# A change to a kernel

A Trainium2 kernel in Tile for eight cores. Each change is traced through the code before it is run; then its result is given, and at the end why.

## The inputs

From the reference program:

~~~python
kernel_name = 'mk_hybrid_d1_jaxref_r8_71bbf6'
~~~

The reference program's inputs, by name, type and shape, before any split over the cores:

~~~text
L0_attn_a_in_features: bfloat16 [8, 512, 128]
L0_attn_a_w_q: bfloat16 [1024, 128]
L0_attn_a_w_k: bfloat16 [1024, 128]
L0_attn_a_w_v: bfloat16 [1024, 128]
L0_attn_a_w_o: bfloat16 [128, 1024]
L0_attn_b_Wq: bfloat16 [16, 128, 64]
L0_attn_b_Wk: bfloat16 [16, 128, 64]
L0_attn_b_Wv: bfloat16 [16, 128, 64]
L0_attn_b_Wo: bfloat16 [1024, 128]
L0_attn_b_gamma: bfloat16 [128]
L0_attn_b_beta: bfloat16 [128]
L0_ffn_Win: bfloat16 [128, 64]
L0_ffn_bin_: bfloat16 [64]
L0_ffn_W1: bfloat16 [64, 16]
L0_ffn_b1: bfloat16 [64, 16]
L0_ffn_W2: bfloat16 [64, 16]
L0_ffn_b2: bfloat16 [64]
L0_ffn_Wout: bfloat16 [64, 128]
L0_ffn_bout: bfloat16 [128]
~~~

## The kernel

This version passes the check below.

~~~python
from concourse import bass, mybir
F32 = mybir.dt.float32
BF16 = mybir.dt.bfloat16
ACT = mybir.ActivationFunctionType
ALU = mybir.AluOpType
def input_shard_spec():
    return {"L0_attn_a_in_features": (("core_a", "core_b", "hbm"), None, None)}
def kernel(tc, ins, outs):
    nc = tc.nc
    x_in = ins["L0_attn_a_in_features"]
    out = outs[0]
    with (
        tc.sbuf_pool(name="const", bufs=1) as cp,
        tc.sbuf_pool(name="work", bufs=1) as wp,
        tc.psum_pool(name="ps", bufs=1) as pp,
    ):
        def mm_tile(shape, dt=F32, name="mm"):
            return pp.tile(shape, dt, tag="mm", bufs=2, name=name)
        x0 = cp.tile([128, 4, 128], BF16, name="x0")
        nc.sync.dma_start(out=x0[:], in_=x_in[0].rearrange("(t p) d -> p t d", p=128))
        wqa = cp.tile([128, 8, 128], BF16, name="wqa")
        wka = cp.tile([128, 8, 128], BF16, name="wka")
        wva = cp.tile([128, 8, 128], BF16, name="wva")
        woa = cp.tile([128, 1024], BF16, name="woa")
        nc.scalar.dma_start(out=wqa[:], in_=ins["L0_attn_a_w_q"][:, :].rearrange("(p c) i -> p c i", p=128))
        nc.sync.dma_start(out=wka[:], in_=ins["L0_attn_a_w_k"][:, :].rearrange("(p c) i -> p c i", p=128))
        nc.scalar.dma_start(out=wva[:], in_=ins["L0_attn_a_w_v"][:, :].rearrange("(p c) i -> p c i", p=128))
        nc.sync.dma_start(out=woa[:], in_=ins["L0_attn_a_w_o"][:, :])
        wqb = cp.tile([128, 16, 64], BF16, name="wqb")
        wkb = cp.tile([128, 16, 64], BF16, name="wkb")
        wvb = cp.tile([128, 16, 64], BF16, name="wvb")
        wob = cp.tile([128, 8, 128], BF16, name="wob")
        win = cp.tile([128, 2, 64], BF16, name="win")
        binf = cp.tile([128, 1], BF16, name="binf")
        w1 = cp.tile([128, 8], BF16, name="w1")
        b1 = cp.tile([128, 8], BF16, name="b1")
        w2 = cp.tile([128, 8], BF16, name="w2")
        w2f = cp.tile([64, 16], BF16, name="w2f")
        b1f = cp.tile([64, 16], BF16, name="b1f")
        b2 = cp.tile([64, 1], BF16, name="b2")
        wout = cp.tile([128, 128], BF16, name="wout")
        woutb = cp.tile([65, 128], BF16, name="woutb")
        gam = cp.tile([128, 128], BF16, name="gam")
        bet = cp.tile([128, 128], BF16, name="bet")
        i = ins
        g = nc.gpsimd
        for k in range(2):
            nc.scalar.dma_start(out=win[:, k, :], in_=i["L0_ffn_Win"][:, :])
            hs = slice(64 * k, 64 * k + 64)
            nc.scalar.dma_start(out=wout[hs, :], in_=i["L0_ffn_Wout"][:, :])
            nc.scalar.dma_start(out=w1[hs, :], in_=i["L0_ffn_W1"][:, 8 * k : 8 * k + 8])
            nc.scalar.dma_start(out=b1[hs, :], in_=i["L0_ffn_b1"][:, 8 * k : 8 * k + 8])
            nc.scalar.dma_start(out=w2[hs, :], in_=i["L0_ffn_W2"][:, 8 * k : 8 * k + 8])
            nc.scalar.dma_start(out=binf[hs, :], in_=i["L0_ffn_bin_"][:].unsqueeze(1))
        nc.sync.dma_start(out=w2f[:], in_=i["L0_ffn_W2"][:, :])
        nc.sync.dma_start(out=b1f[:], in_=i["L0_ffn_b1"][:, :])
        nc.sync.dma_start(out=b2[:], in_=i["L0_ffn_b2"][:].unsqueeze(1))
        nc.sync.dma_start(out=woutb[0:64, :], in_=i["L0_ffn_Wout"][:, :])
        nc.sync.dma_start(out=woutb[64:65, :], in_=i["L0_ffn_bout"][:].unsqueeze(0))
        nc.sync.dma_start(out=wqb[:], in_=i["L0_attn_b_Wq"][:, :, :].rearrange("h d e -> d h e"))
        nc.sync.dma_start(out=wkb[:], in_=i["L0_attn_b_Wk"][:, :, :].rearrange("h d e -> d h e"))
        nc.sync.dma_start(out=wvb[:], in_=i["L0_attn_b_Wv"][:, :, :].rearrange("h d e -> d h e"))
        nc.sync.dma_start(out=wob[:], in_=i["L0_attn_b_Wo"][:, :].rearrange("(c p) d -> p c d", p=128))
        nc.sync.dma_start(out=gam[:], in_=i["L0_attn_b_gamma"][:].partition_broadcast(128))
        nc.sync.dma_start(out=bet[:], in_=i["L0_attn_b_beta"][:].partition_broadcast(128))
        ident = cp.tile([128, 128], BF16, name="ident")
        nc.vector.memset(ident[:], 1.0)
        g.affine_select(ident[:], ident[:], pattern=[[1, 128]], compare_op=ALU.is_equal, fill=0.0, base=0, channel_multiplier=-1)
        mhalf = cp.tile([128, 4], F32, name="mhalf")
        nc.vector.memset(mhalf[:], -0.5)
        def rstd_of(var, eps, n, name):
            ve = wp.tile([128, n], F32, name=f"ve_{name}")
            rs = wp.tile([128, n], F32, name=f"rs_{name}")
            nc.vector.tensor_scalar_add(ve[:], var, eps)
            g.tensor_tensor(rs[:], ve[:], mhalf[:, :n], ALU.pow)
            return rs
        def layernorm_T(x, ts, xnT, name, xn_keep=None):
            n = len(ts)
            st = wp.tile([128, n, 6], F32, name=f"st_{name}")
            mv = wp.tile([128, n, 2], F32, name=f"mv_{name}")
            for j, t in enumerate(ts):
                nc.vector.bn_stats(st[:, j, :], x[:, t, :])
                nc.vector.bn_aggr(mv[:, j, :], st[:, j, :])
            rs = rstd_of(mv[:, :, 1], 1e-5, n, name)
            xn = xn_keep if xn_keep is not None else wp.tile([128, 4, 128], BF16, name=f"xn_{name}")
            for j, t in enumerate(ts):
                nc.vector.tensor_scalar(xn[:, t, :], x[:, t, :], mv[:, j, 0:1], rs[:, j : j + 1], ALU.subtract, ALU.mult)
            pt = mm_tile([128, n, 128], BF16, name=f"pt_{name}")
            for j, t in enumerate(ts):
                nc.tensor.transpose(pt[:, j, :], xn[:, t, :], ident[:])
            nc.any.tensor_copy(xnT[:, ts[0] * 128 : (ts[-1] + 1) * 128].rearrange("p (t q) -> p t q", q=128), pt[:])
            return xn
        amat = cp.tile([128, 128], BF16, name="amat")
        bmat = cp.tile([128, 128], BF16, name="bmat")
        pa = mm_tile([128, 128], name="pa")
        for c in range(8):
            nc.tensor.matmul(pa[:], lhsT=wqa[:, c, :], rhs=wka[:, c, :], start=c == 0, stop=c == 7)
        nc.any.tensor_copy(amat[:], pa[:])
        woT = cp.tile([128, 8, 128], BF16, name="woT")
        pw = mm_tile([128, 8, 128], BF16, name="pw")
        wov = woa[:].rearrange("o (p c) -> o p c", c=8)
        for c in range(8):
            nc.tensor.transpose(pw[:, c, :], wov[:, :, c], ident[:])
        nc.any.tensor_copy(woT[:], pw[:])
        pb = mm_tile([128, 128], name="pb")
        for c in range(8):
            nc.tensor.matmul(pb[:], lhsT=wva[:, c, :], rhs=woT[:, c, :], start=c == 0, stop=c == 7)
        nc.any.tensor_copy(bmat[:], pb[:])
        xnT1 = cp.tile([128, 512], BF16, name="xnT1")
        layernorm_T(x0, [0, 1, 2, 3], xnT1, "l1")
        tq = cp.tile([128, 512], BF16, name="tq")
        ptq = mm_tile([128, 512], name="ptq")
        nc.tensor.matmul(ptq[:], lhsT=amat[:], rhs=xnT1[:], start=True, stop=True)
        nc.any.tensor_copy(tq[:], ptq[:])
        vb = cp.tile([128, 4, 132], BF16, name="vb")
        nc.vector.memset(vb[:, :, 128:129], 1.0)
        pvb = mm_tile([128, 4, 128], name="pvb")
        for t in range(4):
            nc.tensor.matmul(pvb[:, t, :], lhsT=xnT1[:, t * 128 : t * 128 + 128], rhs=bmat[:], start=True, stop=True)
        nc.any.tensor_copy(vb[:, :, 0:128], pvb[:])
        x1 = cp.tile([128, 4, 128], F32, name="x1")
        lsum = cp.tile([128, 68], F32, name="lsum")
        pe_tiles = []
        for kt in range(4):
            w = 512 - kt * 128
            ps = pp.tile([128, 1024], F32, tag="S", bufs=2, name="s_a")
            nc.tensor.matmul(ps[:, :w], lhsT=xnT1[:, kt * 128 : kt * 128 + 128], rhs=tq[:, kt * 128 :], start=True, stop=True)
            pe = wp.tile([128, w], BF16, name=f"pa_{kt}")
            nc.scalar.activation(pe[:], ps[:, :w], ACT.Exp, scale=1.0 / 32.0)
            g.affine_select(pe[:, 0:128], pe[:, 0:128], pattern=[[1, 128]], compare_op=ALU.is_ge, fill=0.0, base=0, channel_multiplier=-1)
            pe_tiles.append(pe)
        for t in range(4):
            po = pp.tile([128, 455], F32, tag="pv", bufs=2, name="po_a")
            for kt in range(t + 1):
                nc.tensor.matmul(po[:, 0:129], lhsT=pe_tiles[kt][:, (t - kt) * 128 : (t - kt) * 128 + 128], rhs=vb[:, kt, 0:129], start=kt == 0, stop=kt == t)
            nc.vector.reciprocal(lsum[:, 64 + t : 65 + t], po[:, 128:129])
            nc.vector.scalar_tensor_tensor(x1[:, t, :], po[:, 0:128], lsum[:, 64 + t : 65 + t], x0[:, t, :], ALU.mult, ALU.add)
        nb1 = cp.tile([128, 8], F32, name="nb1")
        g.tensor_scalar(nb1[:], b1[:], -1.0, None, ALU.mult)
        w1s = cp.tile([128, 8], F32, name="w1s")
        g.tensor_copy(w1s[:], w1[:])
        w2s = cp.tile([128, 8], F32, name="w2s")
        g.tensor_copy(w2s[:], w2[:])
        w2o = cp.tile([128, 8, 128], BF16, name="w2o")
        for c in range(8):
            g.tensor_scalar(w2o[:, c, :], wout[:], w2s[:, c : c + 1], None, ALU.mult)
        tmp16 = cp.tile([64, 16], F32, name="tmp16")
        g.tensor_tensor(tmp16[:], w2f[:], b1f[:], ALU.mult)
        gs = cp.tile([64, 1], F32, name="gs")
        nc.vector.reduce_sum(gs[:], tmp16[:], axis=mybir.AxisListType.X)
        g0 = cp.tile([65, 128], BF16, name="g0")
        nc.vector.memset(g0[:], 1.0)
        nc.vector.tensor_scalar(g0[0:64, :], g0[0:64, :], gs[:], b2[:], ALU.mult, ALU.add) if False else None
        gs2 = cp.tile([64, 1], F32, name="gs2")
        nc.vector.tensor_tensor(gs2[:], gs[:], b2[:], ALU.add)
        nc.vector.tensor_scalar(g0[0:64, :], g0[0:64, :], gs2[:], None, ALU.mult)
        pcb = mm_tile([128, 128], name="pcb")
        nc.tensor.matmul(pcb[:], lhsT=g0[:], rhs=woutb[:], start=True, stop=True)
        cb = cp.tile([128, 128], F32, name="cb")
        nc.any.tensor_copy(cb[:], pcb[:])
        def ffn(x, xnT, ts, dst, name):
            n = len(ts)
            w = n * 128
            cols = slice(ts[0] * 128, ts[0] * 128 + w)
            xc = wp.tile([128, n, 128], F32, name=f"xc_{name}")
            for j, t in enumerate(ts):
                g.tensor_tensor(xc[:, j, :], x[:, t, :], cb[:], ALU.add)
            ps = mm_tile([128, w], name=f"ps_{name}")
            nc.tensor.matmul(ps[:], lhsT=win[:].rearrange("p k m -> p (k m)"), rhs=xnT[:, cols], start=True, stop=True)
            s = wp.tile([128, w], BF16, name=f"s_{name}")
            nc.vector.tensor_scalar(s[:], ps[:], binf[:], None, ALU.add)
            h = wp.tile([128, 8, w], BF16, name=f"h_{name}")
            for c in range(8):
                nc.vector.tensor_scalar(h[:, c, :], s[:], w1s[:, c : c + 1], nb1[:, c : c + 1], ALU.mult, ALU.max)
            po = mm_tile([128, n, 128], name=f"pf_{name}")
            for j in range(n):
                for c in range(8):
                    nc.tensor.matmul(po[:, j, :], lhsT=h[:, c, j * 128 : j * 128 + 128], rhs=w2o[:, c, :], start=c == 0, stop=c == 7)
            nc.vector.tensor_tensor(dst[:, ts[0] : ts[0] + n, :], po[:], xc[:], ALU.add)
        xnT2 = cp.tile([128, 512], BF16, name="xnT2")
        x2 = cp.tile([128, 4, 128], F32, name="x2")
        for hh, ts in enumerate(([0, 1], [2, 3])):
            layernorm_T(x1, ts, xnT2, f"l2_{hh}")
            ffn(x1, xnT2, ts, x2, f"f1_{hh}")
        wqT = cp.tile([128, 8, 128], BF16, name="wqT")
        wkT = cp.tile([128, 8, 128], BF16, name="wkT")
        for src, dst in ((wqb, wqT), (wkb, wkT)):
            pw = mm_tile([128, 8, 128], BF16, name="pwqk")
            for c in range(8):
                nc.tensor.transpose(pw[:, c, :], src[:, 2 * c : 2 * c + 2, :].rearrange("p h e -> p (h e)"), ident[:])
            nc.any.tensor_copy(dst[:], pw[:])
        ah = cp.tile([128, 16, 128], BF16, name="ah")
        for q4 in range(2):
            for par in range(2):
                pah = mm_tile([128, 4, 128], name="pah")
                r = slice(64 * par, 64 * par + 64)
                for c in range(4):
                    nc.tensor.matmul(pah[:, c, :], lhsT=wqT[r, q4 * 4 + c, :], rhs=wkT[r, q4 * 4 + c, :], start=True, stop=True)
                nc.any.tensor_copy(ah[:].rearrange("p (a c b) j -> p a c b j", a=2, b=2)[:, q4, :, par, :], pah[:])
        xn3 = cp.tile([128, 4, 128], BF16, name="xn3")
        xnT3 = cp.tile([128, 512], BF16, name="xnT3")
        va = cp.tile([128, 4, 16, 65], BF16, name="va")
        nc.vector.memset(va[:, :, :, 64:65], 1.0)
        x2b = cp.tile([128, 4, 128], F32, name="x2b")
        x3 = cp.tile([128, 4, 128], F32, name="x3")
        xnT4 = cp.tile([128, 512], BF16, name="xnT4")
        x4 = cp.tile([128, 4, 128], BF16, name="x4")
        PVG = [(0, 6), (6, 11), (11, 16)]
        def attn_b(t):
            layernorm_T(x2, [t], xnT3, f"l3_{t}", xn_keep=xn3)
            g.tensor_tensor(x2b[:, t, :], x2[:, t, :], bet[:], ALU.add)
            qc = slice(t * 128, t * 128 + 128)
            th = wp.tile([128, 16, 128], BF16, name="th", bufs=2)
            for q4 in range(4):
                pth = mm_tile([128, 4, 128], name="pth")
                for c in range(4):
                    nc.tensor.matmul(pth[:, c, :], lhsT=ah[:, q4 * 4 + c, :], rhs=xnT3[:, qc], start=True, stop=True)
                nc.any.tensor_copy(th[:, q4 * 4 : q4 * 4 + 4, :], pth[:])
            for hf in range(2):
                pv = mm_tile([128, 8, 64], name="pvv")
                nc.tensor.matmul(pv[:].rearrange("p h e -> p (h e)"), lhsT=xnT3[:, qc], rhs=wvb[:, hf * 8 : hf * 8 + 8, :].rearrange("p h e -> p (h e)"), start=True, stop=True)
                nc.any.tensor_copy(va[:, t, hf * 8 : hf * 8 + 8, 0:64], pv[:])
            blocks = [(q4, kt) for q4 in range(4) for kt in range(t, -1, -1)]
            pexp = wp.tile([128, 16, 512], BF16, name="pexp", bufs=2)
            loc = {}
            for b0 in range(0, len(blocks), 2):
                ps = pp.tile([128, 1024], F32, tag="S", bufs=2, name="s_b")
                for u in range(2):
                    q4, kt = blocks[b0 + u]
                    loc[(q4, kt)] = b0 + u
                    nc.tensor.matmul(ps[:, u * 512 : u * 512 + 512], lhsT=xnT3[:, kt * 128 : kt * 128 + 128], rhs=th[:, q4 * 4 : q4 * 4 + 4, :].rearrange("p h q -> p (h q)"), start=True, stop=True)
                nc.scalar.activation(pexp[:, b0 : b0 + 2, :].rearrange("p a q -> p (a q)"), ps[:], ACT.Exp, scale=0.125)
                for u in range(2):
                    q4, kt = blocks[b0 + u]
                    if kt == t:
                        dg = pexp[:, b0 + u, :].rearrange("p (h q) -> p h q", q=128)
                        g.affine_select(dg, dg, pattern=[[0, 4], [1, 128]], compare_op=ALU.is_ge, fill=0.0, base=0, channel_multiplier=-1)
            ctx = wp.tile([128, 16, 64], BF16, name="ctx", bufs=2)
            for (h0, h1) in PVG:
                n = h1 - h0
                po = pp.tile([128, 455], F32, tag="pv", bufs=2, name="po_b")
                for h in range(h0, h1):
                    for kt in range(t + 1):
                        nc.tensor.matmul(po[:, (h - h0) * 65 : (h - h0) * 65 + 65], lhsT=pexp[:, loc[(h // 4, kt)], (h % 4) * 128 : (h % 4) * 128 + 128], rhs=va[:, kt, h, :], start=kt == 0, stop=kt == t)
                pv3 = po[:, 0 : n * 65].rearrange("p (h e) -> p h e", e=65)
                rl = lsum[:, t * 16 + h0 : t * 16 + h1]
                nc.vector.reciprocal(rl, pv3[:, :, 64])
                nc.vector.tensor_tensor(ctx[:, h0:h1, :], pv3[:, :, 0:64], rl.unsqueeze(2).to_broadcast([128, n, 64]), ALU.mult)
            ctxT = wp.tile([128, 8, 128], BF16, name="ctxT", bufs=2)
            pct = mm_tile([128, 8, 128], BF16, name="pct")
            for c in range(8):
                nc.tensor.transpose(pct[:, c, :], ctx[:, 2 * c : 2 * c + 2, :].rearrange("p h e -> p (h e)"), ident[:])
            nc.any.tensor_copy(ctxT[:], pct[:])
            py = mm_tile([128, 128], name="py")
            for c in range(8):
                nc.tensor.matmul(py[:], lhsT=ctxT[:, c, :], rhs=wob[:, c, :], start=c == 0, stop=c == 7)
            y = wp.tile([128, 128], F32, name="y", bufs=2)
            nc.vector.tensor_tensor(y[:], py[:], xn3[:, t, :], ALU.add)
            st = wp.tile([128, 6], F32, name="sty", bufs=2)
            mv = wp.tile([128, 2], F32, name="mvy", bufs=2)
            nc.vector.bn_stats(st[:], y[:])
            nc.vector.bn_aggr(mv[:], st[:])
            rs = rstd_of(mv[:, 1:2], 1e-3, 1, f"y{t}")
            yg = wp.tile([128, 128], F32, name="yg", bufs=2)
            nc.vector.scalar_tensor_tensor(yg[:], y[:], mv[:, 0:1], gam[:], ALU.subtract, ALU.mult)
            nc.vector.scalar_tensor_tensor(x3[:, t, :], yg[:], rs[:], x2b[:, t, :], ALU.mult, ALU.add)
            layernorm_T(x3, [t], xnT4, f"l4_{t}")
            ffn(x3, xnT4, [t], x4, f"f2_{t}")
        for t in range(4):
            attn_b(t)
            every = wp.tile([128, 8, 128], BF16, name=f"every{t}")
            mine = x4[:, t, :]
            with tc.collective(replica_groups=[list(range(8))], shared_outs=[every[:]], sems=1) as cc:
                (recv,) = cc.sems
                cc.remote_dma_broadcast_einops(every[:], mine, remote_sem=recv, repeat="R p f -> S p R f")
                cc.wait_inc(recv, 16, acquire=[every[:]])
            nc.sync.dma_start(out=out[:, t * 128 : t * 128 + 128, :].rearrange("b p d -> p b d"), in_=every[:])
~~~

## The check

Each version is built for the chip and then run in the instruction-level simulator with its race detector on. The run must end, and the outputs must be finite and agree with the reference within bounds. A version can fail by a data race, a semaphore race, a deadlock, NaN or inf, wrong values, a read of memory that it has not written, or a refusal by the build. The simulator fills memory that was never written with NaN and refuses most reads of bytes that still belong to an earlier tile. Tile gives a tile its slot at its first write; tiles of one tag take their slots in the order in which the code first writes them, while other ready work may be reordered; a deadlock over slots is found when the kernel is built.

## Change 1, to the kernel above

~~~diff
--- before.py
+++ after.py
@@ -4,7 +4,7 @@
 ACT = mybir.ActivationFunctionType
 ALU = mybir.AluOpType
 def input_shard_spec():
-    return {"L0_attn_a_in_features": (("core_a", "core_b", "hbm"), None, None)}
+    return {}
 def kernel(tc, ins, outs):
     nc = tc.nc
     x_in = ins["L0_attn_a_in_features"]
@@ -16,58 +16,56 @@
     ):
         def mm_tile(shape, dt=F32, name="mm"):
             return pp.tile(shape, dt, tag="mm", bufs=2, name=name)
+        ff = lambda n: ins["L0_ffn_" + n]
+        g = nc.gpsimd
         x0 = cp.tile([128, 4, 128], BF16, name="x0")
-        nc.sync.dma_start(out=x0[:], in_=x_in[0].rearrange("(t p) d -> p t d", p=128))
+        pid = nc.sync.partition_id()
+        nc.sync.dma_start(out=x0[:], in_=x_in[bass.ds(pid, 1), :, :].rearrange("b (t p) d -> p (b t) d", p=128))
         wqa = cp.tile([128, 8, 128], BF16, name="wqa")
         wka = cp.tile([128, 8, 128], BF16, name="wka")
         wva = cp.tile([128, 8, 128], BF16, name="wva")
         woa = cp.tile([128, 1024], BF16, name="woa")
         nc.scalar.dma_start(out=wqa[:], in_=ins["L0_attn_a_w_q"][:, :].rearrange("(p c) i -> p c i", p=128))
         nc.sync.dma_start(out=wka[:], in_=ins["L0_attn_a_w_k"][:, :].rearrange("(p c) i -> p c i", p=128))
-        nc.scalar.dma_start(out=wva[:], in_=ins["L0_attn_a_w_v"][:, :].rearrange("(p c) i -> p c i", p=128))
-        nc.sync.dma_start(out=woa[:], in_=ins["L0_attn_a_w_o"][:, :])
+        nc.scalar.dma_start(out=woa[:], in_=ins["L0_attn_a_w_o"][:, :])
+        nc.sync.dma_start(out=wva[:], in_=ins["L0_attn_a_w_v"][:, :].rearrange("(p c) i -> p c i", p=128))
+        win = cp.tile([128, 2, 64], BF16, name="win")
+        wout = cp.tile([128, 128], BF16, name="wout")
+        w1 = cp.tile([128, 8], BF16, name="w1")
+        b1 = cp.tile([128, 8], BF16, name="b1")
+        w2 = cp.tile([128, 8], BF16, name="w2")
+        binf = cp.tile([128, 1], BF16, name="binf")
+        b2 = cp.tile([128, 1], BF16, name="b2")
+        bout = cp.tile([1, 128], BF16, name="bout")
+        nc.sync.dma_start(out=win[:], in_=ff("Win")[:, :].unsqueeze(1).to_broadcast([128, 2, 64]))
+        for tl, nm in ((w1, "W1"), (b1, "b1"), (w2, "W2")):
+            for k in range(2):
+                g.dma_start(out=tl[64 * k : 64 * k + 64, :], in_=ff(nm)[:, 8 * k : 8 * k + 8])
+        for k in range(2):
+            hs = slice(64 * k, 64 * k + 64)
+            nc.scalar.dma_start(out=wout[hs, :], in_=ff("Wout")[:, :])
+            nc.scalar.dma_start(out=binf[hs, :], in_=ff("bin_")[:].unsqueeze(1))
+            nc.scalar.dma_start(out=b2[hs, :], in_=ff("b2")[:].unsqueeze(1))
+        nc.scalar.dma_start(out=bout[:], in_=ff("bout")[:].unsqueeze(0))
         wqb = cp.tile([128, 16, 64], BF16, name="wqb")
         wkb = cp.tile([128, 16, 64], BF16, name="wkb")
         wvb = cp.tile([128, 16, 64], BF16, name="wvb")
         wob = cp.tile([128, 8, 128], BF16, name="wob")
-        win = cp.tile([128, 2, 64], BF16, name="win")
-        binf = cp.tile([128, 1], BF16, name="binf")
-        w1 = cp.tile([128, 8], BF16, name="w1")
-        b1 = cp.tile([128, 8], BF16, name="b1")
-        w2 = cp.tile([128, 8], BF16, name="w2")
-        w2f = cp.tile([64, 16], BF16, name="w2f")
-        b1f = cp.tile([64, 16], BF16, name="b1f")
-        b2 = cp.tile([64, 1], BF16, name="b2")
-        wout = cp.tile([128, 128], BF16, name="wout")
-        woutb = cp.tile([65, 128], BF16, name="woutb")
         gam = cp.tile([128, 128], BF16, name="gam")
         bet = cp.tile([128, 128], BF16, name="bet")
-        i = ins
-        g = nc.gpsimd
-        for k in range(2):
-            nc.scalar.dma_start(out=win[:, k, :], in_=i["L0_ffn_Win"][:, :])
-            hs = slice(64 * k, 64 * k + 64)
-            nc.scalar.dma_start(out=wout[hs, :], in_=i["L0_ffn_Wout"][:, :])
-            nc.scalar.dma_start(out=w1[hs, :], in_=i["L0_ffn_W1"][:, 8 * k : 8 * k + 8])
-            nc.scalar.dma_start(out=b1[hs, :], in_=i["L0_ffn_b1"][:, 8 * k : 8 * k + 8])
-            nc.scalar.dma_start(out=w2[hs, :], in_=i["L0_ffn_W2"][:, 8 * k : 8 * k + 8])
-            nc.scalar.dma_start(out=binf[hs, :], in_=i["L0_ffn_bin_"][:].unsqueeze(1))
-        nc.sync.dma_start(out=w2f[:], in_=i["L0_ffn_W2"][:, :])
-        nc.sync.dma_start(out=b1f[:], in_=i["L0_ffn_b1"][:, :])
-        nc.sync.dma_start(out=b2[:], in_=i["L0_ffn_b2"][:].unsqueeze(1))
-        nc.sync.dma_start(out=woutb[0:64, :], in_=i["L0_ffn_Wout"][:, :])
-        nc.sync.dma_start(out=woutb[64:65, :], in_=i["L0_ffn_bout"][:].unsqueeze(0))
-        nc.sync.dma_start(out=wqb[:], in_=i["L0_attn_b_Wq"][:, :, :].rearrange("h d e -> d h e"))
-        nc.sync.dma_start(out=wkb[:], in_=i["L0_attn_b_Wk"][:, :, :].rearrange("h d e -> d h e"))
-        nc.sync.dma_start(out=wvb[:], in_=i["L0_attn_b_Wv"][:, :, :].rearrange("h d e -> d h e"))
-        nc.sync.dma_start(out=wob[:], in_=i["L0_attn_b_Wo"][:, :].rearrange("(c p) d -> p c d", p=128))
-        nc.sync.dma_start(out=gam[:], in_=i["L0_attn_b_gamma"][:].partition_broadcast(128))
-        nc.sync.dma_start(out=bet[:], in_=i["L0_attn_b_beta"][:].partition_broadcast(128))
+        nc.sync.dma_start(out=wqb[:], in_=ins["L0_attn_b_Wq"][:, :, :].rearrange("h d e -> d h e"))
+        nc.sync.dma_start(out=wkb[:], in_=ins["L0_attn_b_Wk"][:, :, :].rearrange("h d e -> d h e"))
+        nc.sync.dma_start(out=wvb[:], in_=ins["L0_attn_b_Wv"][:, :, :].rearrange("h d e -> d h e"))
+        nc.sync.dma_start(out=wob[:], in_=ins["L0_attn_b_Wo"][:, :].rearrange("(c p) d -> p c d", p=128))
+        nc.sync.dma_start(out=gam[:], in_=ins["L0_attn_b_gamma"][:].partition_broadcast(128))
+        nc.sync.dma_start(out=bet[:], in_=ins["L0_attn_b_beta"][:].partition_broadcast(128))
         ident = cp.tile([128, 128], BF16, name="ident")
         nc.vector.memset(ident[:], 1.0)
         g.affine_select(ident[:], ident[:], pattern=[[1, 128]], compare_op=ALU.is_equal, fill=0.0, base=0, channel_multiplier=-1)
         mhalf = cp.tile([128, 4], F32, name="mhalf")
         nc.vector.memset(mhalf[:], -0.5)
+        warm = cp.tile([128, 4], F32, name="warm")
+        nc.scalar.activation(warm[:], mhalf[:], ACT.Exp)
         def rstd_of(var, eps, n, name):
             ve = wp.tile([128, n], F32, name=f"ve_{name}")
             rs = wp.tile([128, n], F32, name=f"rs_{name}")
@@ -88,76 +86,48 @@
             pt = mm_tile([128, n, 128], BF16, name=f"pt_{name}")
             for j, t in enumerate(ts):
                 nc.tensor.transpose(pt[:, j, :], xn[:, t, :], ident[:])
-            nc.any.tensor_copy(xnT[:, ts[0] * 128 : (ts[-1] + 1) * 128].rearrange("p (t q) -> p t q", q=128), pt[:])
+            nc.vector.tensor_copy(xnT[:, ts[0] * 128 : (ts[-1] + 1) * 128].rearrange("p (t q) -> p t q", q=128), pt[:])
             return xn
         amat = cp.tile([128, 128], BF16, name="amat")
         bmat = cp.tile([128, 128], BF16, name="bmat")
         pa = mm_tile([128, 128], name="pa")
         for c in range(8):
             nc.tensor.matmul(pa[:], lhsT=wqa[:, c, :], rhs=wka[:, c, :], start=c == 0, stop=c == 7)
-        nc.any.tensor_copy(amat[:], pa[:])
+        nc.scalar.copy(amat[:], pa[:])
         woT = cp.tile([128, 8, 128], BF16, name="woT")
         pw = mm_tile([128, 8, 128], BF16, name="pw")
         wov = woa[:].rearrange("o (p c) -> o p c", c=8)
         for c in range(8):
             nc.tensor.transpose(pw[:, c, :], wov[:, :, c], ident[:])
-        nc.any.tensor_copy(woT[:], pw[:])
+        nc.scalar.copy(woT[:], pw[:])
         pb = mm_tile([128, 128], name="pb")
         for c in range(8):
             nc.tensor.matmul(pb[:], lhsT=wva[:, c, :], rhs=woT[:, c, :], start=c == 0, stop=c == 7)
-        nc.any.tensor_copy(bmat[:], pb[:])
-        xnT1 = cp.tile([128, 512], BF16, name="xnT1")
-        layernorm_T(x0, [0, 1, 2, 3], xnT1, "l1")
-        tq = cp.tile([128, 512], BF16, name="tq")
-        ptq = mm_tile([128, 512], name="ptq")
-        nc.tensor.matmul(ptq[:], lhsT=amat[:], rhs=xnT1[:], start=True, stop=True)
-        nc.any.tensor_copy(tq[:], ptq[:])
-        vb = cp.tile([128, 4, 132], BF16, name="vb")
-        nc.vector.memset(vb[:, :, 128:129], 1.0)
-        pvb = mm_tile([128, 4, 128], name="pvb")
-        for t in range(4):
-            nc.tensor.matmul(pvb[:, t, :], lhsT=xnT1[:, t * 128 : t * 128 + 128], rhs=bmat[:], start=True, stop=True)
-        nc.any.tensor_copy(vb[:, :, 0:128], pvb[:])
-        x1 = cp.tile([128, 4, 128], F32, name="x1")
-        lsum = cp.tile([128, 68], F32, name="lsum")
-        pe_tiles = []
-        for kt in range(4):
-            w = 512 - kt * 128
-            ps = pp.tile([128, 1024], F32, tag="S", bufs=2, name="s_a")
-            nc.tensor.matmul(ps[:, :w], lhsT=xnT1[:, kt * 128 : kt * 128 + 128], rhs=tq[:, kt * 128 :], start=True, stop=True)
-            pe = wp.tile([128, w], BF16, name=f"pa_{kt}")
-            nc.scalar.activation(pe[:], ps[:, :w], ACT.Exp, scale=1.0 / 32.0)
-            g.affine_select(pe[:, 0:128], pe[:, 0:128], pattern=[[1, 128]], compare_op=ALU.is_ge, fill=0.0, base=0, channel_multiplier=-1)
-            pe_tiles.append(pe)
-        for t in range(4):
-            po = pp.tile([128, 455], F32, tag="pv", bufs=2, name="po_a")
-            for kt in range(t + 1):
-                nc.tensor.matmul(po[:, 0:129], lhsT=pe_tiles[kt][:, (t - kt) * 128 : (t - kt) * 128 + 128], rhs=vb[:, kt, 0:129], start=kt == 0, stop=kt == t)
-            nc.vector.reciprocal(lsum[:, 64 + t : 65 + t], po[:, 128:129])
-            nc.vector.scalar_tensor_tensor(x1[:, t, :], po[:, 0:128], lsum[:, 64 + t : 65 + t], x0[:, t, :], ALU.mult, ALU.add)
+        nc.scalar.copy(bmat[:], pb[:])
         nb1 = cp.tile([128, 8], F32, name="nb1")
         g.tensor_scalar(nb1[:], b1[:], -1.0, None, ALU.mult)
         w1s = cp.tile([128, 8], F32, name="w1s")
         g.tensor_copy(w1s[:], w1[:])
         w2s = cp.tile([128, 8], F32, name="w2s")
         g.tensor_copy(w2s[:], w2[:])
+        tmp8 = cp.tile([128, 8], F32, name="tmp8")
+        g.tensor_tensor(tmp8[:], w2s[:], b1[:], ALU.mult)
         w2o = cp.tile([128, 8, 128], BF16, name="w2o")
-        for c in range(8):
-            g.tensor_scalar(w2o[:, c, :], wout[:], w2s[:, c : c + 1], None, ALU.mult)
-        tmp16 = cp.tile([64, 16], F32, name="tmp16")
-        g.tensor_tensor(tmp16[:], w2f[:], b1f[:], ALU.mult)
-        gs = cp.tile([64, 1], F32, name="gs")
-        nc.vector.reduce_sum(gs[:], tmp16[:], axis=mybir.AxisListType.X)
-        g0 = cp.tile([65, 128], BF16, name="g0")
-        nc.vector.memset(g0[:], 1.0)
-        nc.vector.tensor_scalar(g0[0:64, :], g0[0:64, :], gs[:], b2[:], ALU.mult, ALU.add) if False else None
-        gs2 = cp.tile([64, 1], F32, name="gs2")
-        nc.vector.tensor_tensor(gs2[:], gs[:], b2[:], ALU.add)
-        nc.vector.tensor_scalar(g0[0:64, :], g0[0:64, :], gs2[:], None, ALU.mult)
-        pcb = mm_tile([128, 128], name="pcb")
-        nc.tensor.matmul(pcb[:], lhsT=g0[:], rhs=woutb[:], start=True, stop=True)
+        g.tensor_tensor(w2o[:], wout[:].unsqueeze(1).to_broadcast([128, 8, 128]), w2s[:].unsqueeze(2).to_broadcast([128, 8, 128]), ALU.mult)
         cb = cp.tile([128, 128], F32, name="cb")
-        nc.any.tensor_copy(cb[:], pcb[:])
+        def ffn_const():
+            gs = cp.tile([128, 1], F32, name="gs")
+            nc.vector.reduce_sum(gs[:], tmp8[:], axis=mybir.AxisListType.X)
+            gs2 = cp.tile([128, 1], F32, name="gs2")
+            nc.vector.scalar_tensor_tensor(gs2[:], b2[:], 0.5, gs[:], ALU.mult, ALU.add)
+            g0 = cp.tile([128, 128], BF16, name="g0")
+            nc.vector.tensor_copy(g0[:], gs2[:].to_broadcast([128, 128]))
+            one1 = cp.tile([1, 128], BF16, name="one1")
+            nc.vector.memset(one1[:], 1.0)
+            pcb = mm_tile([128, 128], name="pcb")
+            nc.tensor.matmul(pcb[:], lhsT=g0[:], rhs=wout[:], start=True, stop=False)
+            nc.tensor.matmul(pcb[:], lhsT=one1[:], rhs=bout[:], start=False, stop=True)
+            nc.scalar.copy(cb[:], pcb[:])
         def ffn(x, xnT, ts, dst, name):
             n = len(ts)
             w = n * 128
@@ -177,26 +147,14 @@
                 for c in range(8):
                     nc.tensor.matmul(po[:, j, :], lhsT=h[:, c, j * 128 : j * 128 + 128], rhs=w2o[:, c, :], start=c == 0, stop=c == 7)
             nc.vector.tensor_tensor(dst[:, ts[0] : ts[0] + n, :], po[:], xc[:], ALU.add)
+        xnT1 = cp.tile([128, 512], BF16, name="xnT1")
+        tq = cp.tile([128, 512], BF16, name="tq")
+        vb = cp.tile([128, 4, 132], BF16, name="vb")
+        nc.vector.memset(vb[:, :, 128:129], 1.0)
+        x1 = cp.tile([128, 4, 128], F32, name="x1")
+        lsum = cp.tile([128, 68], F32, name="lsum")
         xnT2 = cp.tile([128, 512], BF16, name="xnT2")
         x2 = cp.tile([128, 4, 128], F32, name="x2")
-        for hh, ts in enumerate(([0, 1], [2, 3])):
-            layernorm_T(x1, ts, xnT2, f"l2_{hh}")
-            ffn(x1, xnT2, ts, x2, f"f1_{hh}")
-        wqT = cp.tile([128, 8, 128], BF16, name="wqT")
-        wkT = cp.tile([128, 8, 128], BF16, name="wkT")
-        for src, dst in ((wqb, wqT), (wkb, wkT)):
-            pw = mm_tile([128, 8, 128], BF16, name="pwqk")
-            for c in range(8):
-                nc.tensor.transpose(pw[:, c, :], src[:, 2 * c : 2 * c + 2, :].rearrange("p h e -> p (h e)"), ident[:])
-            nc.any.tensor_copy(dst[:], pw[:])
-        ah = cp.tile([128, 16, 128], BF16, name="ah")
-        for q4 in range(2):
-            for par in range(2):
-                pah = mm_tile([128, 4, 128], name="pah")
-                r = slice(64 * par, 64 * par + 64)
-                for c in range(4):
-                    nc.tensor.matmul(pah[:, c, :], lhsT=wqT[r, q4 * 4 + c, :], rhs=wkT[r, q4 * 4 + c, :], start=True, stop=True)
-                nc.any.tensor_copy(ah[:].rearrange("p (a c b) j -> p a c b j", a=2, b=2)[:, q4, :, par, :], pah[:])
         xn3 = cp.tile([128, 4, 128], BF16, name="xn3")
         xnT3 = cp.tile([128, 512], BF16, name="xnT3")
         va = cp.tile([128, 4, 16, 65], BF16, name="va")
@@ -205,12 +163,59 @@
         x3 = cp.tile([128, 4, 128], F32, name="x3")
         xnT4 = cp.tile([128, 512], BF16, name="xnT4")
         x4 = cp.tile([128, 4, 128], BF16, name="x4")
+        ah = cp.tile([128, 16, 128], BF16, name="ah")
+        def f1(ts):
+            layernorm_T(x0, ts, xnT1, f"l1_{ts[0]}")
+            w = len(ts) * 128
+            cs = slice(ts[0] * 128, ts[0] * 128 + w)
+            ptq = mm_tile([128, w], name="ptq")
+            nc.tensor.matmul(ptq[:], lhsT=amat[:], rhs=xnT1[:, cs], start=True, stop=True)
+            nc.vector.tensor_copy(tq[:, cs], ptq[:])
+        def f1v(ts):
+            pvb = mm_tile([128, len(ts), 128], name="pvb")
+            for j, t in enumerate(ts):
+                nc.tensor.matmul(pvb[:, j, :], lhsT=xnT1[:, t * 128 : t * 128 + 128], rhs=bmat[:], start=True, stop=True)
+            nc.scalar.copy(vb[:, ts[0] : ts[0] + len(ts), 0:128], pvb[:])
+        def f2(t):
+            w = (t + 1) * 128
+            qc = slice(t * 128, t * 128 + 128)
+            ps = pp.tile([128, 1024], F32, tag="S", bufs=2, name="s_a")
+            for kt in range(t, -1, -1):
+                nc.tensor.matmul(ps[:, kt * 128 : kt * 128 + 128], lhsT=xnT1[:, kt * 128 : kt * 128 + 128], rhs=tq[:, qc], start=True, stop=True)
+            pe = wp.tile([128, 4, 128], BF16, name=f"pa_{t}")
+            nc.scalar.activation(pe[:, 0 : t + 1, :].rearrange("p a q -> p (a q)"), ps[:, :w], ACT.Exp, scale=1.0 / 32.0)
+            g.affine_select(pe[:, t, :], pe[:, t, :], pattern=[[1, 128]], compare_op=ALU.is_ge, fill=0.0, base=0, channel_multiplier=-1)
+            po = pp.tile([128, 455], F32, tag="pv", bufs=2, name="po_a")
+            for kt in range(t + 1):
+                nc.tensor.matmul(po[:, 0:129], lhsT=pe[:, kt, :], rhs=vb[:, kt, 0:129], start=kt == 0, stop=kt == t)
+            nc.vector.reciprocal(lsum[:, 64 + t : 65 + t], po[:, 128:129])
+            nc.vector.scalar_tensor_tensor(x1[:, t, :], po[:, 0:128], lsum[:, 64 + t : 65 + t], x0[:, t, :], ALU.mult, ALU.add)
+        def f3(ts):
+            layernorm_T(x1, ts, xnT2, f"l2_{ts[0]}")
+            ffn(x1, xnT2, ts, x2, f"f1_{ts[0]}")
+        def fold_b():
+            wqT = cp.tile([128, 8, 128], BF16, name="wqT")
+            wkT = cp.tile([128, 8, 128], BF16, name="wkT")
+            for src, dst in ((wqb, wqT), (wkb, wkT)):
+                pw = mm_tile([128, 8, 128], BF16, name="pwqk")
+                for c in range(8):
+                    nc.tensor.transpose(pw[:, c, :], src[:, 2 * c : 2 * c + 2, :].rearrange("p h e -> p (h e)"), ident[:])
+                nc.scalar.copy(dst[:], pw[:])
+            for q4 in range(2):
+                for par in range(2):
+                    pah = mm_tile([128, 4, 128], name="pah")
+                    r = slice(64 * par, 64 * par + 64)
+                    for c in range(4):
+                        nc.tensor.matmul(pah[:, c, :], lhsT=wqT[r, q4 * 4 + c, :], rhs=wkT[r, q4 * 4 + c, :], start=True, stop=True)
+                    nc.scalar.copy(ah[:].rearrange("p (a c b) j -> p a c b j", a=2, b=2)[:, q4, :, par, :], pah[:])
         PVG = [(0, 6), (6, 11), (11, 16)]
-        def attn_b(t):
+        ths = {}
+        def f4(t):
             layernorm_T(x2, [t], xnT3, f"l3_{t}", xn_keep=xn3)
             g.tensor_tensor(x2b[:, t, :], x2[:, t, :], bet[:], ALU.add)
             qc = slice(t * 128, t * 128 + 128)
             th = wp.tile([128, 16, 128], BF16, name="th", bufs=2)
+            ths[t] = th
             for q4 in range(4):
                 pth = mm_tile([128, 4, 128], name="pth")
                 for c in range(4):
@@ -219,7 +224,10 @@
             for hf in range(2):
                 pv = mm_tile([128, 8, 64], name="pvv")
                 nc.tensor.matmul(pv[:].rearrange("p h e -> p (h e)"), lhsT=xnT3[:, qc], rhs=wvb[:, hf * 8 : hf * 8 + 8, :].rearrange("p h e -> p (h e)"), start=True, stop=True)
-                nc.any.tensor_copy(va[:, t, hf * 8 : hf * 8 + 8, 0:64], pv[:])
+                nc.vector.tensor_copy(va[:, t, hf * 8 : hf * 8 + 8, 0:64], pv[:])
+        pys = {}
+        def b_(t):
+            th = ths[t]
             blocks = [(q4, kt) for q4 in range(4) for kt in range(t, -1, -1)]
             pexp = wp.tile([128, 16, 512], BF16, name="pexp", bufs=2)
             loc = {}
@@ -250,12 +258,15 @@
             pct = mm_tile([128, 8, 128], BF16, name="pct")
             for c in range(8):
                 nc.tensor.transpose(pct[:, c, :], ctx[:, 2 * c : 2 * c + 2, :].rearrange("p h e -> p (h e)"), ident[:])
-            nc.any.tensor_copy(ctxT[:], pct[:])
+            nc.vector.tensor_copy(ctxT[:], pct[:])
             py = mm_tile([128, 128], name="py")
             for c in range(8):
                 nc.tensor.matmul(py[:], lhsT=ctxT[:, c, :], rhs=wob[:, c, :], start=c == 0, stop=c == 7)
             y = wp.tile([128, 128], F32, name="y", bufs=2)
             nc.vector.tensor_tensor(y[:], py[:], xn3[:, t, :], ALU.add)
+            pys[t] = y
+        def g_(t):
+            y = pys[t]
             st = wp.tile([128, 6], F32, name="sty", bufs=2)
             mv = wp.tile([128, 2], F32, name="mvy", bufs=2)
             nc.vector.bn_stats(st[:], y[:])
@@ -266,12 +277,39 @@
             nc.vector.scalar_tensor_tensor(x3[:, t, :], yg[:], rs[:], x2b[:, t, :], ALU.mult, ALU.add)
             layernorm_T(x3, [t], xnT4, f"l4_{t}")
             ffn(x3, xnT4, [t], x4, f"f2_{t}")
-        for t in range(4):
-            attn_b(t)
-            every = wp.tile([128, 8, 128], BF16, name=f"every{t}")
-            mine = x4[:, t, :]
+        def gather(t0, n):
+            every = wp.tile([128, 8, n * 128], BF16, name=f"every{t0}")
+            mine = x4[:, t0 : t0 + n, :].rearrange("p t f -> p (t f)")
             with tc.collective(replica_groups=[list(range(8))], shared_outs=[every[:]], sems=1) as cc:
                 (recv,) = cc.sems
                 cc.remote_dma_broadcast_einops(every[:], mine, remote_sem=recv, repeat="R p f -> S p R f")
                 cc.wait_inc(recv, 16, acquire=[every[:]])
-            nc.sync.dma_start(out=out[:, t * 128 : t * 128 + 128, :].rearrange("b p d -> p b d"), in_=every[:])
+            for j in range(n):
+                t = t0 + j
+                nc.sync.dma_start(out=out[:, t * 128 : t * 128 + 128, :].rearrange("b p d -> p b d"), in_=every[:, :, j * 128 : j * 128 + 128])
+        f1([0, 1])
+        f1v([0, 1])
+        f2(0)
+        f2(1)
+        f3([0, 1])
+        f1([2, 3])
+        f1v([2, 3])
+        f2(2)
+        f2(3)
+        ffn_const()
+        fold_b()
+        f4(0)
+        f4(1)
+        f3([2, 3])
+        b_(0)
+        f4(2)
+        b_(1)
+        g_(0)
+        f4(3)
+        b_(2)
+        g_(1)
+        b_(3)
+        g_(2)
+        gather(0, 3)
+        g_(3)
+        gather(3, 1)
~~~

### Trace

1. Hunks in order.
 - `input_shard_spec` returns `{}`, and `x0` is loaded from `x_in[bass.ds(pid, 1), :, :]`.
 - The weight loads move between queues. `w2f`, `b1f`, `woutb` go; `b2` becomes [128,1], `bout` [1,128] is new, `win` is one broadcast DMA.
 - `warm` and an Exp on `mhalf` are added.
 - Several `nc.any` copies become `nc.vector` or `nc.scalar`.
 - `w2o` becomes one broadcast multiply, `tmp8` replaces `tmp16`, and the production of `cb` moves into `ffn_const()`.
 - The straight-line body becomes `f1`, `f1v`, `f2`, `f3`, `fold_b`, `f4`, `b_`, `g_`, `gather`.
 - The tail calls these in a new order. The four gathers become `gather(0, 3)` and `gather(3, 1)`.

2. The input. With no shard spec, `x_in` would be whole on each core, and row `pid` replaces row 0. The slice [1,512,128] under "b (t p) d -> p (b t) d" gives [128,4,128], the shape of `x0`. The register is taken on `nc.sync`, the engine that issues the DMA. How device coordinates map to `pid` is not printed, so the row order rests on the helper; the shapes agree.

3. The loads. `win[:]` [128,2,64] takes `ff("Win")[:, :].unsqueeze(1).to_broadcast([128, 2, 64])`: source repeated, destination elements each named once. Is that permitted? The Trainium skill's DMA page lets a source repeat and warns only about repeated destinations. `w1`, `b1`, `w2` are filled in halves k=0 (partitions 0 to 63) and k=1 (64 to 127). `wout`, `binf`, `b2` likewise get both halves. Every partition of each has a writer.

4. Constant arithmetic. `tmp8 = w2s * b1` is [128,8]; partition p holds hidden columns 0 to 7 for p<64 and 8 to 15 for p>=64. `gs2 = 0.5*b2 + gs`. Contracting 128 partitions against `wout`, which holds Wout twice, adds the two partial sums and twice 0.5*b2, so the former (gs+b2) times Wout appears. The second matmul, K=1, adds `bout` with `start=False` over the same [128,128] region just started. The numbers agree with the old `pcb`.

5. `w2o` multiplies `wout` broadcast over c with `w2s` broadcast over columns, both [128,8,128], SBUF operands on GpSimd. No PSUM operand appears there. `warm` reads `mhalf` after its memset; nobody reads `warm`. All closed by those writers.

6. Where is `cb` written and read? The tile is made by `cb = cp.tile([128, 128], F32, name="cb")`. Its only write is `nc.scalar.copy(cb[:], pcb[:])`, now inside `def ffn_const()`, so it is emitted only at the call. The read is in `ffn`: `g.tensor_tensor(xc[:, j, :], x[:, t, :], cb[:], ALU.add)`.

7. The tail by hand: `f1([0, 1])`, `f1v([0, 1])`, `f2(0)`, `f2(1)`, then `f3([0, 1])`. That runs `layernorm_T(x1, [0,1], xnT2, "l2_0")` and `ffn(x1, xnT2, [0,1], x2, "f1_0")`. With j=0, t=0 the GpSimd add reads all of `cb`. At this point no `ffn_const()` has been called; it comes after `f1([2, 3])`, `f1v([2, 3])`, `f2(2)`, `f2(3)`. The text therefore emits two reads of `cb` (j=0 and j=1) ahead of its only write.

8. Can reordering put the write first? Dependencies follow the order of emission: the later write stands after the earlier read as a write-after-read. A schedule that honours it keeps the read first. In the earlier version `nc.any.tensor_copy(cb[:], pcb[:])` stood before the first `ffn` call, so the read had a producer. Here it has none, and `cb` has not even received a slot, since a slot is given at the first write. The bytes read are never-written memory on every schedule; had they been passed along, `xc` would carry NaN into `x2`. This is a finding.

9. Other reads against the call order. `f1([0,1])` uses `amat`, written earlier by `nc.scalar.copy(amat[:], pa[:])`. `f2(0)` reads `tq[:, 0:128]` and `vb[:, 0, 0:129]`; column 128 has its memset, 0 to 127 come from `f1v([0,1])`. `f2(3)` reads key tiles 0 to 3, with tiles 2 and 3 from `f1([2,3])` and `f1v([2,3])`. `ah` is written by `fold_b()` before `f4(0)`. `f4(2)` follows `f3([2, 3])`, which fills `x2` tiles 2 and 3. Only `cb` is misplaced.

10. `f2` masks `pe[:, t, :]`, the diagonal tile; the exp covers columns 0 to (t+1)*128, all written by the kt loop. For t=3 that is 512 columns, one 2 KiB bank. Each matmul there is a complete group, so clearing bits for the next slice loses no partial sum.

11. Rotation. `th` has two slots: t=0 and t=1 are filled, `b_(0)` reads slot 0, then `f4(2)` takes it; `b_(1)` precedes `f4(3)`. `y` has two: y0 and y1 are made, then `g_(0)` precedes `b_(3)`, but does it precede `b_(2)`? Order is `b_(1)`, `g_(0)`, `f4(3)`, `b_(2)`, so yes; `g_(1)` precedes `b_(3)`. No cycle. `pcb` and the `pah` tiles each have an immediate copy out of tag "mm".

12. The gathers. `gather(0, 3)` follows `g_(2)`, so `x4` tiles 0 to 2 are written; `every0` is [128,8,384], BF16, 6144 bytes, and `every3` 2048 bytes, equal to the former four tiles together. Each has its own `recv` and one `wait_inc(recv, 16, acquire=[every[:]])` before the output DMAs. The source [128,384] matches "p f".

13. Weighing. One fault is certain on every schedule: `f3([0, 1])` reads `cb` before anything writes it. Nothing earlier in the program fails on the printed lines. The forecast is a read of unwritten memory, met at the first `xc` add; a NaN in the output would only be its consequence, and a refusal by the build over the missing producer is the less likely form.

Verdict before the run: it reads memory that it has not written, or goes out of bounds (chance of passing: 3 in 100).

### Result

The version read memory that it had not written, or went out of bounds.

~~~text
concourse.bass_interp.WorkerFailure: Worker process crashed during simulation: 1 (exit code 1), 2 (exit code 1), 3 (exit code 1), 4 (exit code 1), 5 (exit code 1), 6 (exit code 1), 7 (exit code 1), 8 (exit code 1)
Worker 1 raised RuntimeError: Attempt to read data for sbuf tensor cb_199 (id: 36) accessed memory that's uninitialized
(The other workers' errors are in this exception's `raised`, and on stderr.)
~~~

## Trying a fix

Step 7 found this fault: the message's `cb_199` is the tile `cb`, which the `xc` add of `f3([0, 1])` reads before the later `ffn_const()` writes it. All eight workers failed; worker 1's error is printed. The repair moves that call ahead of `f3([0, 1])`, the first reader.

~~~diff
--- before.py
+++ after.py
@@ -292,4 +292,5 @@
         f2(0)
         f2(1)
+        ffn_const()
         f3([0, 1])
         f1([2, 3])
@@ -297,5 +298,4 @@
         f2(2)
         f2(3)
-        ffn_const()
         fold_b()
         f4(0)
~~~

With the call ahead of `f3([0, 1])`, `nc.scalar.copy(cb[:], pcb[:])` precedes every `ffn` call. Its inputs `tmp8`, `b2`, `wout` and `bout` are all written earlier. No tile is added; `pcb` takes its turn in the two slots of tag `mm` and is copied out at once. What remains is a fault hidden behind the first: the K=1 matmul that accumulates into `pcb`, the row picked by `pid`, or the wider gather. None looks wrong on the printed lines. Chance of passing: 88 in 100.

The patched version passed the check.

The pass confirms that calling `ffn_const()` ahead of `f3([0, 1])` gives `cb` its producer, and that the `pid` row, the K=1 matmul into `pcb` and both gathers hold in the check; the patched version was not run on a chip. It cures the fault. It gives up only the later place of that one call in the tail. Any place between the definition of `ffn_const` and `f3([0, 1])` would also supply the write.

## Why change 1 failed

The rule is Tile's own: it takes dependencies from the order in which the code emits instructions, and a function body emits nothing until it is called. A write emitted after a read can only be ordered behind it.

In the passing kernel `nc.any.tensor_copy(cb[:], pcb[:])` stood in straight-line code ahead of the first `ffn` call.

On a chip (not run) the add would take whatever bytes that SBUF held, and `xc` carries them into `x2`, so the result would be harmed.

The trace in hindsight. The forecast was right. Steps 6 to 8 decided it and hold. Step 2 left the mapping of `pid` to the input row to lines not printed. The patched version keeps that load, so its pass settles the mapping for the check. The trace named no second fault, and the run of the patched version showed none.

To carry over. When straight-line setup code is moved into a function, compare the place of its call with the first reader of each tile it writes; here `ffn_const()` had to be called before the first `ffn`.
